# A change to a kernel

A Trainium2 kernel in raw Bass. Each change is traced through the code before it is run; then its result is given, and at the end why.

## The inputs

From the reference program:

~~~python
kernel_name = 'mk_adaln_ffn_d1_seqx_r4_e41378'
_drawn_inputs = setup_inputs
def setup_inputs(seed: int=0):
    np.random.seed(seed)
    _w = jnp.asarray
    def _rec_inputs():
        import jax
        import jax.numpy as jnp
        _rk = jax.random.key(seed)
        x = -7.109e-05 + 0.9999 * jax.random.normal(jax.random.fold_in(_rk, 1), (128, 64, 1024), jnp.float32)
        _lenS = 64 - jax.random.randint(jax.random.fold_in(_rk, 7), (128,), 0, max(1, 64 // 4) + 1, jnp.int32)
        _lenS2 = 64 - jax.random.randint(jax.random.fold_in(_rk, 8), (128,), 0, max(1, 64 // 4) + 1, jnp.int32)
        itok_B_0_15 = jax.random.randint(jax.random.fold_in(_rk, 11), (128,), 0, 16, jnp.int32)
        return (x, itok_B_0_15)
    x, itok_B_0_15 = _rec_inputs()
    def _L0_cond_setup():
        import jax, jax.numpy as jnp
        import numpy as np
        NUM_CONDITIONS = 16
        IN_CH = 64
        OUT_CH = 64
        B = 64
        T = 1024
        key = jax.random.key(seed)
        k_x, k_w, k_c = jax.random.split(key, 3)
        x = jax.random.normal(k_x, (B, IN_CH, T), dtype=jnp.float32)
        bound = float(np.sqrt(6.0 / IN_CH))
        weights = jax.random.uniform(k_w, (NUM_CONDITIONS, IN_CH, OUT_CH), dtype=jnp.float32, minval=-bound, maxval=bound)
        condition = jax.random.randint(k_c, (B,), 0, NUM_CONDITIONS, dtype=jnp.int64)
        return {'x': x, 'weights': weights, 'condition': condition}
    _L0_cond_all = _L0_cond_setup()
    _L0_cond_in = {k: v for k, v in _L0_cond_all.items() if k in ('weights',)}
    del _L0_cond_all
    def _L0_ffn_setup():
        import jax, jax.numpy as jnp
        import numpy as np
        FP8_MAX = 448.0
        EPS = 1e-12
        key = jax.random.key(seed)
        k1, k2 = jax.random.split(key)
        x = jax.random.normal(k1, (4, 512, 1024), dtype=jnp.float32)
        weight = jax.random.normal(k2, (1024, 1024), dtype=jnp.float32) * 0.02
        bias = jnp.zeros((1024,), dtype=jnp.float32)
        return {'x': x, 'weight': weight, 'bias': bias}
    _L0_ffn_all = _L0_ffn_setup()
    _L0_ffn_in = {k: v for k, v in _L0_ffn_all.items() if k in ('weight', 'bias')}
    del _L0_ffn_all
    return {'x': x, 'itok_B_0_15': itok_B_0_15, 'L0_cond_weights': _L0_cond_in['weights'], 'L0_ffn_weight': _L0_ffn_in['weight'], 'L0_ffn_bias': _L0_ffn_in['bias']}
def setup_inputs(seed=0):
    import zlib
    import numpy as np
    out = dict(_drawn_inputs(seed))
    spreads = {'L0_ffn_bias': (0.0, 0.1)}
    factors = {}
    for name, (base, spread) in spreads.items():
        noise = np.random.default_rng([zlib.crc32(name.encode()), seed]).standard_normal(out[name].shape)
        drawn = base * np.exp(spread * noise) if base else spread * noise
        out[name] = jnp.asarray(drawn.astype(out[name].dtype))
    for name, factor in factors.items():
        out[name] = (out[name] * factor).astype(out[name].dtype)
    return out
~~~

## The kernel

This version passes the check below.

~~~python
import concourse.bass as bass
from concourse import mybir
from contextlib import ExitStack
F32 = mybir.dt.float32
F16 = mybir.dt.float16
I16 = mybir.dt.int16
I32 = mybir.dt.int32
ALU = mybir.AluOpType
ACT = mybir.ActivationFunctionType
AX_X = mybir.AxisListType.X
P = 128
BANK = 512
Q_MAX = 448.0
EPS = 1e-12
RING = 8
SELS = 4
SLOTS = 49
TRANSIT = 5
HOLD = 6
def adaln_ffn_kernel(nc: bass.Bass, x, x_half, cond, cond_w, ffn_wt, ffn_b, out):
    B, C, T = x.shape
    D = C
    NCOND = cond_w.shape[1] // D
    _, O = ffn_wt.shape
    PAIRS = B * C // P
    TC = T // P
    HALVES = O // BANK
    TURNS = PAIRS // RING
    GROUPS = PAIRS // SELS
    assert 2 * C == P and NCOND * D == T and T == 2 * BANK and O == HALVES * BANK and TC == 8 and PAIRS == 64
    x_rows = x.rearrange("b c t -> (b c) t")
    out_rows = out.rearrange("b c t -> (b c) t")
    LAST = PAIRS - RING
    PLACED = LAST - 1
    IN_PSUM = (PAIRS - 3, PAIRS - 2, PAIRS - 1)
    spilled = [13 + 8 * k // 3 for k in range(14)]
    flipped = list(range(4, 48, 8))
    kept = [p for p in range(PLACED) if p not in spilled and p not in flipped]
    N_SPILL = len(spilled)
    assert len(kept) + len(flipped) == SLOTS - RING and not set(spilled) & set(flipped)
    W_AT = SLOTS - TC
    W_SCALE_AT = 34
    W_GROUP = 9
    def w_max_at(c):
        return 14 + 2 * c
    def w_clip_at(c):
        return 38 + 2 * c
    def w_free_at(c):
        return 38 + 4 * (c // 2)
    def place_first():
        free = [(0, slot, None) for slot in range(RING, W_AT)]
        free += [(w_free_at(c), W_AT + c, PAIRS + c) for c in range(TC)]
        slot_of, before = {}, {}
        for p in range(PLACED):
            taken = min((f for f in free if f[0] <= p), key=lambda f: f[:2])
            free.remove(taken)
            slot_of[p], before[p] = taken[1:]
            if p in spilled:
                free.append((p + HOLD, taken[1], p))
        return slot_of, before
    slot_of, before = place_first()
    def x_slot(p):
        return SLOTS if p == PAIRS - 1 else p % RING
    def y_slot(p):
        return slot_of[p] if p < PLACED else p % RING
    N_X = 2
    AHEAD = 2
    CYCLE = 16
    CYCLE_AT = AHEAD + 1 + CYCLE
    order = [PAIRS - 3, PAIRS - 2, PLACED, PAIRS - 1] + list(range(PLACED + 1, PAIRS - len(IN_PSUM))) + kept + spilled
    for k, p in enumerate(flipped):
        order.insert(20 + 7 * k, p)
    flip_steps = [order.index(p) for p in flipped]
    emptied = [n for n in range(CYCLE_AT - 1, PAIRS) if order[n] in kept]
    back_at = [emptied[j * len(emptied) // N_SPILL] for j in range(N_SPILL)]
    FLIP_ROUND = 11
    FLIP_TURN = 8
    def rounds(n):
        return sum(k not in flip_steps for k in range(n + 1))
    in_x_q = [n for n in range(PAIRS) if n not in flip_steps and n != AHEAD]
    def y_before(n):
        return n if n == AHEAD else n - 1
    def result_before(n):
        return n - 3 if AHEAD < n <= AHEAD + 2 else n - CYCLE if n >= CYCLE_AT else None
    def x_slot2(n):
        if n < N_X:
            return x_slot(order[n])
        return y_slot2(y_before(n)) if result_before(n) is None else x_slot2(result_before(n))
    def y_slot2(n):
        return y_slot2(back_at[spilled.index(order[n])]) if order[n] in spilled else y_slot(order[n])
    def x_count(p):
        return p // RING + (p % RING > 0)
    LAST_PARTS = [slice(0, BANK), slice(BANK, BANK + BANK // 2), slice(BANK + BANK // 2, O)]
    FIRST_PIECES = [(0, 1), (1, 3), (3, TC)]
    with ExitStack() as ctx:
        def sb(name, shape, dt):
            return ctx.enter_context(nc.sbuf_tensor(name, shape, dt))
        def sem(name):
            return ctx.enter_context(nc.semaphore(name))
        slots = sb("slots", [P, SLOTS + 1, T], F32)
        w_qt = sb("w_qt", [P, TC, O], F16)
        w_sel = sb("w_sel", [P, SELS, P], F32)
        x_q = sb("x_q", [P, 2, T], I16)
        cond_in = sb("cond_in", [1, B], I32)
        w_max = sb("w_max", [P, TC], F32)
        y_max = sb("y_max", [P, PAIRS + 1], F32)
        part_max = sb("part_max", [P, 2], F32)
        all_max = sb("all_max", [P, 2], F32)
        scale = sb("scale", [P, 2], F32)
        scal = sb("scal", [P, 3], F32)
        y_dram = nc.dram_tensor("y_dram", [N_SPILL * P, T], F32)
        bias = slots[:, SLOTS, :]
        w_all = slots[:, SLOTS, :].rearrange("p (k d) -> p k d", k=NCOND)
        consts = x_q[:, :, :].rearrange("p b t -> p (b t)").bitcast(F32)
        ident = consts[:, 0:P]
        ones = consts[:, P:2 * P]
        cond_raw = consts[0:1, 2 * P:2 * P + B].bitcast(I32)
        x_q_ahead = w_sel[:, :, :].rearrange("p q d -> p (q d)").bitcast(I16)
        w_pair = consts[:, 3 * P:4 * P]
        def x_q_of(n):
            return x_q_ahead if n == AHEAD else x_q[:, in_x_q.index(n) % 2, :]
        def turned(k):
            return slots[:, y_slot2(flip_steps[k]), 0:BANK].bitcast(F16)
        def w_raw(c):
            return slots[:, W_AT + c, :]
        def w_int(c):
            return w_qt[:, c, :].bitcast(I16)
        ps_y = ctx.enter_context(nc.psum_tensor("ps_y", [P, 2, T], F32))
        ps_o = ctx.enter_context(nc.psum_tensor("ps_o", [P, 2, O], F32))
        last_quarter = ps_y[:, 0, 0:BANK // 2]
        max_rows = ps_o[:, 0, 0:P]
        unread = ps_o[:, 0, BANK:]
        def y_at(p):
            return ps_o[:, 1, :] if p == IN_PSUM[0] else ps_y[:, p % 2, :]
        s_cond = sem("cond_ready")
        s_wcond = sem("cond_w_loaded")
        s_wload = [sem(f"w_loaded{c}") for c in range(TC)]
        s_xload = [sem(f"x_loaded{r}") for r in range(RING)]
        s_spill = [sem(f"y_spilled{r}") for r in range(TRANSIT)]
        s_xback = [sem(f"x_loaded_again{r}") for r in range(RING)]
        s_yback = [sem(f"y_back{r}") for r in range(4)]
        s_stored = [sem(f"out_stored{r}") for r in range(RING)]
        s_zero = sem("consts_zeroed")
        s_ones = sem("ones_ready")
        s_const = sem("consts_ready")
        s_sel = sem("w_sel_ready")
        s_bias = sem("bias_loaded")
        s_chain = sem("dve_chain")
        s_part = sem("max_of_each_partition")
        s_rows = sem("max_in_all_rows")
        s_scal = sem("scales_ready")
        s_wint = sem("w_rounded")
        s_wclip = sem("w_clipped")
        s_round = sem("y_rounded")
        s_biased = sem("x_plus_bias_ready")
        s_xq = sem("x_q_ready")
        s_xhalf = {p: [sem(f"x{p}_loaded{h}") for h in range(2)] for p in (0, PAIRS - 1)}
        s_yfirst = sem("last_y_first_half_done")
        s_rfirst = sem("first_pieces_rounded")
        s_xqfirst = sem("first_pieces_of_x_q_ready")
        s_flround = sem("flipped_y_rounded")
        s_flclip = sem("flipped_y_clipped")
        s_turned = [sem(f"flipped_y_turned{k}") for k in range(len(flipped))]
        s_warm = sem("array_kept_busy")
        s_y = sem("y_done")
        s_yred = sem("y_reduced")
        s_ycopy = sem("y_copied")
        s_main = sem("product_done")
        s_fin = sem("out_ready")
        block = ctx.enter_context(nc.Block())
        @block.sync
        def _(sp):
            def load_x(p):
                if p in s_xhalf:
                    for h in range(2):
                        half_t = slice(h * BANK, (h + 1) * BANK)
                        sp.dma_start(slots[:, x_slot(p), half_t], x_rows[p * P:(p + 1) * P, half_t]
                                     ).then_inc(s_xhalf[p][h], 16)
                    return
                rows = x_half[flipped.index(p)] if p in flipped else x_rows[p * P:(p + 1) * P, :]
                sp.dma_start(slots[:, p % RING, :], rows).then_inc(s_xload[p % RING], 16)
            def spill(p):
                sp.wait_ge(s_ycopy, 2 + p + 1)
                j = spilled.index(p)
                sp.dma_start(y_dram[j * P:(j + 1) * P, :], slots[:, y_slot(p), :]).then_inc(s_spill[j % TRANSIT], 16)
            sp.dma_start(slots[:, SLOTS, :], cond_w).then_inc(s_wcond, 16)
            for p in range(RING):
                load_x(p)
            for p in range(LAST):
                sp.wait_ge(s_y, RING + p + 1)
                if p < PLACED:
                    load_x(p + RING)
                if p - 1 in spilled:
                    spill(p - 1)
                if p % 3 == 0 and p // 3 < TC:
                    c = p // 3
                    sp.dma_start(w_raw(c), ffn_wt[c * P:(c + 1) * P, :]).then_inc(s_wload[c], 16)
            def load_again(n):
                m = result_before(n)
                if m is None:
                    sp.wait_ge(s_round, rounds(y_before(n)))
                else:
                    sp.wait_ge(s_stored[m % RING], 16 * (m // RING + 1))
                sp.dma_start(slots[:, x_slot2(n), :], x_rows[order[n] * P:(order[n] + 1) * P, :]
                             ).then_inc(s_xback[n % RING], 16)
            def store(n):
                sp.wait_ge(s_fin, 2 + n + 1)
                sp.dma_start(out_rows[order[n] * P:(order[n] + 1) * P, :], slots[:, x_slot2(n), :]
                             ).then_inc(s_stored[n % RING], 16)
            def y_back(j):
                sp.wait_ge(s_round, rounds(back_at[j]))
                sp.dma_start(slots[:, y_slot2(back_at[j]), :], y_dram[j * P:(j + 1) * P, :]).then_inc(s_yback[j % 4], 16)
            sp.wait_ge(s_sel, PAIRS)
            load_x(PAIRS - 1)
            sp.wait_ge(s_y, RING + PAIRS)
            sp.dma_start(bias, ffn_b.rearrange("(a o) -> a o", a=1).broadcast_to([P, O])).then_inc(s_bias, 16)
            load_again(AHEAD)
            loaded = AHEAD + 1
            for n in range(PAIRS - 1):
                if n < AHEAD:
                    store(n)
                ahead = n + 3 if n + 3 < CYCLE_AT else n + 6
                while loaded <= min(ahead, PAIRS - 1):
                    load_again(loaded)
                    loaded += 1
                if n >= AHEAD:
                    store(n)
                if n in back_at:
                    y_back(back_at.index(n))
            for k, part in enumerate(LAST_PARTS):
                sp.wait_ge(s_fin, 2 + PAIRS + k)
                sp.dma_start(out_rows[order[PAIRS - 1] * P:(order[PAIRS - 1] + 1) * P, part],
                             slots[:, x_slot2(PAIRS - 1), part]).then_inc(s_stored[RING - 1], 16)
            for r in range(RING):
                sp.wait_ge(s_stored[r], 16 * (TURNS + (r == RING - 1) * (len(LAST_PARTS) - 1)))
        @block.gpsimd
        def _(pool):
            pool.memset(w_sel[:, :, :], 0.0).then_inc(s_zero, 1)
            pool.memset(ident, 0.0).then_inc(s_zero, 1)
            pool.wait_ge(s_zero, 2)
            pool.affine_select(out=ident, in_=ident, compare_op=ALU.not_equal, fill=1.0, base=0,
                               pattern=[[-1, P]], channel_multiplier=1).then_inc(s_const, 1)
            def select(group, first=False, flip=False, chunks=()):
                for q in range(SELS):
                    if q % 2 == 0:
                        _, idx = nc.values_load_multi_w_load_instructions(
                            cond_in[0:1, bass.ds((group * SELS + q) * 2, 4)], engines=[mybir.EngineType.Pool],
                            min_val=0, max_val=NCOND - 1,
                            skip_runtime_bounds_check_because="cond_in is clamped to the table's range")
                    if first and q == 0:
                        pool.wait_ge(s_wcond, 16)
                    pool.wait_ge(s_y, group * SELS + (RING - SELS + q + 1))
                    for h in range(2):
                        for g in range(2):
                            if g == h or (flip and q == 0):
                                rows, cols = slice(g * C, (g + 1) * C), slice(h * D, (h + 1) * D)
                                block_w = w_all[rows, bass.ds(idx[2 * (q % 2) + h], 1), :].rearrange("p a d -> p (a d)")
                                last = pool.tensor_copy(w_pair[rows, cols] if flip and q == 0 else w_sel[rows, q, cols],
                                                        block_w)
                    last.then_inc(s_sel, 1)
                    if chunks and q % 2 == 1:
                        pool.wait_ge(s_sel, group * SELS + q + 1)
                        round_w(chunks[q // 2])
                        pool.wait_ge(s_wint, 1 + chunks[q // 2] + 1)
            def round_w(c):
                pool.wait_ge(s_wint, 1 + c)
                pool.tensor_scalar(w_int(c), w_raw(c), scal[:, 0:1], 0.0, ALU.mult, ALU.add).then_inc(s_wint, 1)
            pool.wait_ge(s_const, 1)
            pool.wait_ge(s_cond, 17)
            select(0, first=True)
            with pool.Fori(0, (W_GROUP - 1) // 2) as two:
                select(two * 2 + 1, flip=True)
                select(two * 2 + 2)
            pool.sem_inc(s_wint, 1)
            pool.wait_ge(s_scal, 1)
            for k in range(TC // 2):
                group = W_GROUP + k
                select(group, flip=group * SELS in flipped, chunks=(2 * k, 2 * k + 1))
            with pool.Fori(W_GROUP + TC // 2, GROUPS) as group:
                select(group)
        @block.tensor
        def _(pe):
            pe.sem_inc(s_y, RING)
            pe.sem_inc(s_main, 2)
            def spread_max(col):
                pe.wait_ge(s_part, col + 1)
                pe.matmul(max_rows, part_max[:, col:col + 1].broadcast_to([P, P]), ident, start=True, stop=True
                          ).then_inc(s_rows, 1)
            def keep_busy(count):
                for _ in range(count):
                    last = pe.matmul(unread, w_qt[:, 0, 0:P], w_qt[:, 0, BANK:], start=True, stop=True)
                return last
            def y_of(p):
                pe.wait_ge(s_sel, p + 1)
                if p not in IN_PSUM:
                    pe.wait_ge(s_ycopy, p + 1)
                elif p > IN_PSUM[0]:
                    pe.wait_ge(s_ycopy, 2 + IN_PSUM[0])
                if p not in s_xhalf:
                    pe.wait_ge(s_xload[p % RING], 16 * x_count(p))
                if p in flipped:
                    for g in range(2):
                        for h in range(2):
                            rows, cols = slice(g * C, (g + 1) * C), slice(h * D, (h + 1) * D)
                            last = pe.matmul(y_at(p)[cols, g * BANK:(g + 1) * BANK], w_pair[rows, cols],
                                             slots[rows, p % RING, h * BANK:(h + 1) * BANK], start=True, stop=True,
                                             tile_position=(g * C, h * D))
                    last.then_inc(s_y, 1)
                    return
                for c in range(TC):
                    if p in s_xhalf and c % (TC // 2) == 0:
                        pe.wait_ge(s_xhalf[p][c // (TC // 2)], 16)
                    last = pe.matmul(y_at(p)[:, c * P:(c + 1) * P], slots[:, x_slot(p), c * P:(c + 1) * P],
                                     w_sel[:, p % SELS, :], start=True, stop=True)
                    if p == PAIRS - 1 and c == TC // 2 - 1:
                        last.then_inc(s_yfirst, 1)
                last.then_inc(s_y, 1)
            pe.wait_ge(s_ones, 1)
            for _ in range(10):
                pe.matmul(unread[:, 0:P], ones, ones, start=True, stop=True)
            pe.wait_ge(s_const, 1)
            for p in range(PAIRS - 1):
                if p == W_SCALE_AT:
                    spread_max(0)
                y_of(p)
            pe.wait_ge(s_wclip, TC)
            y_of(PAIRS - 1)
            keep_busy(5)
            spread_max(1)
            keep_busy(6).then_inc(s_warm, 1)
            def product_half(buf, n, c, weights):
                half_out = slice(n * BANK, (n + 1) * BANK)
                return pe.matmul(ps_o[:, buf, half_out], weights[:, c * P:(c + 1) * P].bitcast(F16),
                                 w_qt[:, c, half_out], start=(c == 0), stop=(c == TC - 1))
            def product_waits(n):
                pe.wait_ge(s_fin, n + 1)
                if n in flip_steps:
                    pe.wait_ge(s_turned[flip_steps.index(n)], 16)
                else:
                    pe.wait_ge(s_xq, rounds(n))
            def product(n):
                product_waits(n)
                weights = turned(flip_steps.index(n)) if n in flip_steps else x_q_of(n)
                for c in range(TC):
                    for half in range(HALVES):
                        last = product_half(n % 2, half, c, weights)
                last.then_inc(s_main, 1)
            pe.wait_ge(s_warm, 1)
            for c in range(TC):
                for k, (first, end) in enumerate(FIRST_PIECES):
                    if c == first and end < TC:
                        pe.wait_ge(s_xqfirst, k + 1)
                    if c == first and end == TC:
                        pe.wait_ge(s_xq, 1)
                for n in range(HALVES):
                    last = product_half(0, n, c, x_q_of(0))
            last.then_inc(s_main, 1)
            for n in range(1, PAIRS - 1):
                product(n)
            product_waits(PAIRS - 1)
            for c in range(TC):
                last = product_half(1, 0, c, x_q_of(PAIRS - 1))
            last.then_inc(s_main, 1)
            for part, bank in zip(LAST_PARTS[1:], (ps_o[:, 1, LAST_PARTS[1]], last_quarter)):
                for c in range(TC):
                    last = pe.matmul(bank, x_q_of(PAIRS - 1)[:, c * P:(c + 1) * P].bitcast(F16),
                                     w_qt[:, c, part], start=(c == 0), stop=(c == TC - 1))
                last.then_inc(s_main, 1)
        @block.scalar
        def _(act):
            act.dma_start(cond_raw, cond.rearrange("(a b) -> a b", a=1)).then_inc(s_cond, 16)
            act.sem_inc(s_ycopy, 2)
            for p in range(IN_PSUM[0]):
                slot = y_slot(p)
                gone = before.get(p)
                if gone in spilled:
                    j = spilled.index(gone)
                    act.wait_ge(s_spill[j % TRANSIT], 16 * (j // TRANSIT + 1))
                    act.wait_ge(s_yred, 2 + gone + 1)
                elif gone is not None:
                    act.wait_ge(s_wint, 1 + gone - PAIRS + 1)
                act.wait_ge(s_y, RING + p + 1)
                act.activation(slots[:, slot, :], ps_y[:, p % 2, :], ACT.Copy).then_inc(s_ycopy, 1)
            def round_y(n, y):
                if n in in_x_q[2:]:
                    act.wait_ge(s_main, 2 + in_x_q[in_x_q.index(n) - 2] + 1)
                act.activation(x_q_of(n), y, ACT.Copy, scale=scal[:, 1:2]).then_inc(s_round, 1)
            act.wait_ge(s_scal, 2)
            for n in range(PAIRS):
                if n == 0:
                    for first, end in FIRST_PIECES:
                        piece = slice(first * P, end * P)
                        act.activation(x_q[:, 0, piece], y_at(order[0])[:, piece], ACT.Copy, scale=scal[:, 1:2]
                                       ).then_inc(s_round if end == TC else s_rfirst, 1)
                elif order[n] in IN_PSUM:
                    round_y(n, y_at(order[n]))
                elif n not in flip_steps:
                    if order[n] in spilled:
                        j = spilled.index(order[n])
                        act.wait_ge(s_yback[j % 4], 16 * (j // 4 + 1))
                    round_y(n, slots[:, y_slot2(n), :])
                if n + FLIP_ROUND in flip_steps:
                    k = flip_steps.index(n + FLIP_ROUND)
                    if k == 0:
                        act.wait_ge(s_main, 2 + AHEAD + 1)
                    else:
                        act.wait_ge(s_turned[k - 1], 16)
                    act.activation(x_q_ahead, slots[:, y_slot2(flip_steps[k]), :], ACT.Copy, scale=scal[:, 1:2]
                                   ).then_inc(s_flround, 1)
                if n + FLIP_TURN in flip_steps:
                    k = flip_steps.index(n + FLIP_TURN)
                    act.wait_ge(s_flclip, k + 1)
                    act.dma_start_transpose(turned(k).rearrange("p (c q) -> p c q", c=TC), x_q_ahead.bitcast(F16)
                                            ).then_inc(s_turned[k], 16)
        @block.vector
        def _(dve):
            done = [0]
            def link(ins):
                done[0] += 1
                ins.then_inc(s_chain, 1)
                dve.wait_ge(s_chain, done[0])
            def scales(col):
                dve.wait_ge(s_rows, col + 1)
                link(dve.tensor_reduce(all_max[:, col:col + 1], max_rows, axis=AX_X, op=ALU.max))
                link(dve.tensor_scalar(scale[:, col:col + 1], all_max[:, col:col + 1], 1.0 / Q_MAX, EPS,
                                       ALU.mult, ALU.max))
                dve.reciprocal(scal[:, col:col + 1], scale[:, col:col + 1]).then_inc(s_scal, 1)
            dve.memset(ones, 1.0).then_inc(s_ones, 1)
            dve.sem_inc(s_yred, 2)
            dve.sem_inc(s_fin, 2)
            dve.wait_ge(s_cond, 16)
            dve.tensor_scalar(cond_in[:, :], cond_raw, 0.0, float(NCOND - 1), ALU.max, ALU.min).then_inc(s_cond, 1)
            def reduce_y(p, y):
                dve.tensor_reduce(y_max[:, p:p + 1], y, axis=AX_X, op=ALU.max, apply_absolute_value=True
                                  ).then_inc(s_yred, 1)
            for p in range(IN_PSUM[0]):
                dve.wait_ge(s_ycopy, 2 + p + 1)
                reduce_y(p, slots[:, y_slot(p), :])
                for c in range(TC):
                    if w_max_at(c) == p:
                        dve.wait_ge(s_wload[c], 16)
                        link(dve.tensor_reduce(w_max[:, c:c + 1], w_raw(c), axis=AX_X, op=ALU.max,
                                               apply_absolute_value=True))
                if p == w_max_at(TC):
                    dve.tensor_reduce(part_max[:, 0:1], w_max[:, :], axis=AX_X, op=ALU.max).then_inc(s_part, 1)
                if p == W_SCALE_AT - 1:
                    scales(0)
                for c in range(TC):
                    if w_clip_at(c) == p:
                        dve.wait_ge(s_wint, 1 + c + 1)
                        dve.tensor_scalar(w_qt[:, c, :], w_int(c), -Q_MAX, Q_MAX, ALU.max, ALU.min
                                          ).then_inc(s_wclip, 1)
            for p in IN_PSUM[:-1]:
                dve.wait_ge(s_y, RING + p + 1)
                reduce_y(p, y_at(p))
            p = IN_PSUM[-1]
            for h in range(2):
                if h == 0:
                    dve.wait_ge(s_yfirst, 1)
                else:
                    dve.wait_ge(s_y, RING + p + 1)
                dve.tensor_reduce(y_max[:, p + h:p + h + 1], y_at(p)[:, h * BANK:(h + 1) * BANK], axis=AX_X,
                                  op=ALU.max, apply_absolute_value=True).then_inc(s_yred, 1)
            dve.wait_ge(s_yred, 2 + PAIRS + 1)
            dve.tensor_reduce(part_max[:, 1:2], y_max[:, :], axis=AX_X, op=ALU.max).then_inc(s_part, 1)
            scales(1)
            dve.tensor_tensor(scal[:, 2:3], scale[:, 0:1], scale[:, 1:2], ALU.mult).then_inc(s_scal, 1)
            dve.wait_ge(s_scal, 3)
            def clip(n):
                dve.wait_ge(s_round, rounds(n))
                dve.tensor_scalar(x_q_of(n).bitcast(F16), x_q_of(n), -Q_MAX, Q_MAX, ALU.max, ALU.min
                                  ).then_inc(s_xq, 1)
            def add_bias(n):
                if n >= N_X:
                    dve.wait_ge(s_xback[n % RING], 16 * (n // RING + (n % RING >= N_X)))
                xn = slots[:, x_slot2(n), :]
                dve.tensor_tensor(xn, xn, bias, ALU.add).then_inc(s_biased, 1)
            def finish(n, part=slice(0, O), more=0, product=None):
                dve.wait_ge(s_main, n + 3 + more)
                dve.wait_ge(s_biased, n + 1)
                xn = slots[:, x_slot2(n), part]
                product = ps_o[:, n % 2, part] if product is None else product
                dve.scalar_tensor_tensor(xn, product, scal[:, 2:3], xn, ALU.mult, ALU.add).then_inc(s_fin, 1)
            for k, (first, end) in enumerate(FIRST_PIECES):
                piece = slice(first * P, end * P)
                if end == TC:
                    dve.wait_ge(s_round, 1)
                else:
                    dve.wait_ge(s_rfirst, k + 1)
                dve.tensor_scalar(x_q[:, 0, piece].bitcast(F16), x_q[:, 0, piece], -Q_MAX, Q_MAX, ALU.max, ALU.min
                                  ).then_inc(s_xq if end == TC else s_xqfirst, 1)
            clip(1)
            dve.wait_ge(s_bias, 16)
            add_bias(0)
            for n in range(PAIRS - 2):
                finish(n)
                if n + 2 not in flip_steps:
                    clip(n + 2)
                add_bias(n + 1)
                if n + FLIP_ROUND in flip_steps:
                    dve.wait_ge(s_flround, flip_steps.index(n + FLIP_ROUND) + 1)
                    dve.tensor_scalar(x_q_ahead.bitcast(F16), x_q_ahead, -Q_MAX, Q_MAX, ALU.max, ALU.min
                                      ).then_inc(s_flclip, 1)
            add_bias(PAIRS - 1)
            finish(PAIRS - 2)
            for k, part in enumerate(LAST_PARTS):
                finish(PAIRS - 1, part, k, last_quarter if k == 2 else None)
def kernel(x, itok_B_0_15, L0_cond_weights, L0_ffn_weight, L0_ffn_bias):
    import numpy as np
    import concourse.bacc as bacc
    from concourse.bass_utils import run_bass_kernel_spmd
    by_c = np.asarray(L0_cond_weights).transpose(1, 0, 2).reshape(L0_cond_weights.shape[1], -1)
    pairs = np.asarray(x).reshape(-1, 2, x.shape[1], 2, x.shape[2] // 2)[4:48:8]
    x_half = pairs.transpose(0, 3, 2, 1, 4).reshape(len(pairs), 2 * x.shape[1], x.shape[2])
    inputs = {"x": x, "x_half": x_half, "cond": itok_B_0_15, "cond_w": np.concatenate([by_c, by_c]),
              "ffn_wt": np.asarray(L0_ffn_weight).T, "ffn_b": L0_ffn_bias}
    nc = bacc.Bacc("TRN2", target_bir_lowering=False, num_devices=1, dynamic_dma_scratch_size=512)
    arrays, args = {}, []
    for name, a in inputs.items():
        a = np.ascontiguousarray(a)
        arrays[f"in_{name}"] = a
        args.append(nc.dram_tensor(f"in_{name}", a.shape, mybir.dt.from_np(a.dtype), kind="ExternalInput").ap())
    out = nc.dram_tensor("out", arrays["in_x"].shape, F32, kind="ExternalOutput").ap()
    adaln_ffn_kernel(nc, *args, out)
    result = run_bass_kernel_spmd(nc, [arrays], core_ids=[0])
    return result.results[0]["out"]
~~~

## The check

Each version is built for the chip and then run in the instruction-level simulator with its race detector on. The run must end, and the outputs must be finite and agree with the reference within bounds. A version can fail by a data race, a semaphore race, a deadlock, NaN or inf, wrong values, a read of memory that it has not written, or a refusal by the build. The simulator fills memory that was never written with NaN and refuses most reads of bytes that still belong to an earlier tile.

## Change 1, to the kernel above

~~~diff
--- before.py
+++ after.py
@@ -32,14 +32,21 @@
     out_rows = out.rearrange("b c t -> (b c) t")
     LAST = PAIRS - RING
     PLACED = LAST - 1
-    IN_PSUM = (PAIRS - 3, PAIRS - 2, PAIRS - 1)
-    spilled = [13 + 8 * k // 3 for k in range(14)]
-    flipped = list(range(4, 48, 8))
-    kept = [p for p in range(PLACED) if p not in spilled and p not in flipped]
+    IN_PSUM = (LAST, LAST + 1, PAIRS - 1)
+    spilled = [5, 12, 19, 26, 28, 29, 30, 33, 35, 38, 41, 42, 45, 47]
+    flipped = [PLACED] + list(range(LAST + 2, PAIRS - 1))
+    copied = [p for p in range(PAIRS) if p not in IN_PSUM]
+    kept = [p for p in copied if p not in spilled and p not in flipped]
     N_SPILL = len(spilled)
-    assert len(kept) + len(flipped) == SLOTS - RING and not set(spilled) & set(flipped)
+    assert len(kept) + len(flipped) == SLOTS - 2 and not set(spilled) & set(flipped)
+    def copies(p):
+        return sum(k <= p for k in copied)
+    LAST_SEL = 52
+    FLIP_W = 5
+    selected = list(range(PLACED + 1)) + [PAIRS - 1] + list(range(PLACED + 1, PAIRS - 1))
     W_AT = SLOTS - TC
-    W_SCALE_AT = 34
+    W_AT_PAIR = (2, 5, 8, 9, 15, 17, 20, 22)
+    W_SCALE_AT = 33
     W_GROUP = 9
     def w_max_at(c):
         return 14 + 2 * c
@@ -67,7 +74,7 @@
     AHEAD = 2
     CYCLE = 16
     CYCLE_AT = AHEAD + 1 + CYCLE
-    order = [PAIRS - 3, PAIRS - 2, PLACED, PAIRS - 1] + list(range(PLACED + 1, PAIRS - len(IN_PSUM))) + kept + spilled
+    order = [IN_PSUM[0], IN_PSUM[1], kept[0], IN_PSUM[2]] + kept[1:] + spilled
     for k, p in enumerate(flipped):
         order.insert(20 + 7 * k, p)
     flip_steps = [order.index(p) for p in flipped]
@@ -116,7 +123,7 @@
         ones = consts[:, P:2 * P]
         cond_raw = consts[0:1, 2 * P:2 * P + B].bitcast(I32)
         x_q_ahead = w_sel[:, :, :].rearrange("p q d -> p (q d)").bitcast(I16)
-        w_pair = consts[:, 3 * P:4 * P]
+        w_pair = consts[:, 3 * P:(3 + FLIP_W) * P].rearrange("p (k d) -> p k d", k=FLIP_W)
         def x_q_of(n):
             return x_q_ahead if n == AHEAD else x_q[:, in_x_q.index(n) % 2, :]
         def turned(k):
@@ -125,13 +132,14 @@
             return slots[:, W_AT + c, :]
         def w_int(c):
             return w_qt[:, c, :].bitcast(I16)
-        ps_y = ctx.enter_context(nc.psum_tensor("ps_y", [P, 2, T], F32))
-        ps_o = ctx.enter_context(nc.psum_tensor("ps_o", [P, 2, O], F32))
-        last_quarter = ps_y[:, 0, 0:BANK // 2]
-        max_rows = ps_o[:, 0, 0:P]
-        unread = ps_o[:, 0, BANK:]
+        ps = ctx.enter_context(nc.psum_tensor("ps", [P, 4, T], F32))
+        last_quarter = ps[:, 3, 0:BANK // 2]
+        max_rows = [ps[:, buf, 0:P] for buf in (2, 0)]
+        unread = [ps[:, buf, BANK:] for buf in (2, 0)]
         def y_at(p):
-            return ps_o[:, 1, :] if p == IN_PSUM[0] else ps_y[:, p % 2, :]
+            return ps[:, 2 + IN_PSUM.index(p) if p in IN_PSUM[:2] else p % 2, :]
+        def product_at(n):
+            return ps[:, 2 * (n % 2), :]
         s_cond = sem("cond_ready")
         s_wcond = sem("cond_w_loaded")
         s_wload = [sem(f"w_loaded{c}") for c in range(TC)]
@@ -180,7 +188,7 @@
                 rows = x_half[flipped.index(p)] if p in flipped else x_rows[p * P:(p + 1) * P, :]
                 sp.dma_start(slots[:, p % RING, :], rows).then_inc(s_xload[p % RING], 16)
             def spill(p):
-                sp.wait_ge(s_ycopy, 2 + p + 1)
+                sp.wait_ge(s_ycopy, 2 + copies(p))
                 j = spilled.index(p)
                 sp.dma_start(y_dram[j * P:(j + 1) * P, :], slots[:, y_slot(p), :]).then_inc(s_spill[j % TRANSIT], 16)
             sp.dma_start(slots[:, SLOTS, :], cond_w).then_inc(s_wcond, 16)
@@ -192,8 +200,8 @@
                     load_x(p + RING)
                 if p - 1 in spilled:
                     spill(p - 1)
-                if p % 3 == 0 and p // 3 < TC:
-                    c = p // 3
+                if p in W_AT_PAIR:
+                    c = W_AT_PAIR.index(p)
                     sp.dma_start(w_raw(c), ffn_wt[c * P:(c + 1) * P, :]).then_inc(s_wload[c], 16)
             def load_again(n):
                 m = result_before(n)
@@ -240,26 +248,35 @@
             pool.wait_ge(s_zero, 2)
             pool.affine_select(out=ident, in_=ident, compare_op=ALU.not_equal, fill=1.0, base=0,
                                pattern=[[-1, P]], channel_multiplier=1).then_inc(s_const, 1)
-            def select(group, first=False, flip=False, chunks=()):
+            def place_w(p, h):
+                cols = slice(h * D, (h + 1) * D)
+                if p in flipped:
+                    return slice(0, P), w_pair[:, flipped.index(p) % FLIP_W, cols]
+                rows = slice(h * C, (h + 1) * C)
+                return rows, w_sel[rows, p % SELS, cols]
+            def indices(pairs):
+                _, idx = nc.values_load_multi_w_load_instructions(
+                    cond_in[0:1, bass.ds(pairs * 4, 4)], engines=[mybir.EngineType.Pool], min_val=0, max_val=NCOND - 1,
+                    skip_runtime_bounds_check_because="cond_in is clamped to the table's range")
+                return idx
+            def take(p, idx):
+                for h in range(2):
+                    rows, place = place_w(p, h)
+                    last = pool.tensor_copy(place, w_all[rows, bass.ds(idx[2 * (p % 2) + h], 1), :]
+                                            .rearrange("p a d -> p (a d)"))
+                last.then_inc(s_sel, 1)
+            def select(group, first=False, chunks=()):
                 for q in range(SELS):
                     if q % 2 == 0:
-                        _, idx = nc.values_load_multi_w_load_instructions(
-                            cond_in[0:1, bass.ds((group * SELS + q) * 2, 4)], engines=[mybir.EngineType.Pool],
-                            min_val=0, max_val=NCOND - 1,
-                            skip_runtime_bounds_check_because="cond_in is clamped to the table's range")
+                        idx = indices(group * (SELS // 2) + q // 2)
                     if first and q == 0:
                         pool.wait_ge(s_wcond, 16)
                     pool.wait_ge(s_y, group * SELS + (RING - SELS + q + 1))
-                    for h in range(2):
-                        for g in range(2):
-                            if g == h or (flip and q == 0):
-                                rows, cols = slice(g * C, (g + 1) * C), slice(h * D, (h + 1) * D)
-                                block_w = w_all[rows, bass.ds(idx[2 * (q % 2) + h], 1), :].rearrange("p a d -> p (a d)")
-                                last = pool.tensor_copy(w_pair[rows, cols] if flip and q == 0 else w_sel[rows, q, cols],
-                                                        block_w)
-                    last.then_inc(s_sel, 1)
+                    take(q, idx)
                     if chunks and q % 2 == 1:
                         pool.wait_ge(s_sel, group * SELS + q + 1)
+                        if chunks[0] == 0 and q == 1:
+                            pool.wait_ge(s_scal, 1)
                         round_w(chunks[q // 2])
                         pool.wait_ge(s_wint, 1 + chunks[q // 2] + 1)
             def round_w(c):
@@ -268,41 +285,49 @@
             pool.wait_ge(s_const, 1)
             pool.wait_ge(s_cond, 17)
             select(0, first=True)
-            with pool.Fori(0, (W_GROUP - 1) // 2) as two:
-                select(two * 2 + 1, flip=True)
-                select(two * 2 + 2)
+            with pool.Fori(1, W_GROUP) as group:
+                select(group)
             pool.sem_inc(s_wint, 1)
-            pool.wait_ge(s_scal, 1)
             for k in range(TC // 2):
-                group = W_GROUP + k
-                select(group, flip=group * SELS in flipped, chunks=(2 * k, 2 * k + 1))
-            with pool.Fori(W_GROUP + TC // 2, GROUPS) as group:
-                select(group)
+                select(W_GROUP + k, chunks=(2 * k, 2 * k + 1))
+            for p in selected[LAST_SEL:]:
+                idx = indices(p // 2)
+                done = selected.index(p)
+                if (p in flipped) != (selected[done - 1] in flipped):
+                    pool.wait_ge(s_sel, done)
+                if p in flipped:
+                    k = flipped.index(p)
+                    if k >= FLIP_W:
+                        pool.wait_ge(s_y, RING + flipped[k - FLIP_W] + 1)
+                else:
+                    user = max(n for n in range(p) if n % SELS == p % SELS and n not in flipped)
+                    pool.wait_ge(s_y, RING + user + 1)
+                take(p, idx)
         @block.tensor
         def _(pe):
             pe.sem_inc(s_y, RING)
             pe.sem_inc(s_main, 2)
             def spread_max(col):
                 pe.wait_ge(s_part, col + 1)
-                pe.matmul(max_rows, part_max[:, col:col + 1].broadcast_to([P, P]), ident, start=True, stop=True
+                pe.matmul(max_rows[col], part_max[:, col:col + 1].broadcast_to([P, P]), ident, start=True, stop=True
                           ).then_inc(s_rows, 1)
             def keep_busy(count):
                 for _ in range(count):
-                    last = pe.matmul(unread, w_qt[:, 0, 0:P], w_qt[:, 0, BANK:], start=True, stop=True)
+                    last = pe.matmul(unread[1], w_qt[:, 0, 0:P], w_qt[:, 0, BANK:], start=True, stop=True)
                 return last
             def y_of(p):
-                pe.wait_ge(s_sel, p + 1)
-                if p not in IN_PSUM:
-                    pe.wait_ge(s_ycopy, p + 1)
-                elif p > IN_PSUM[0]:
-                    pe.wait_ge(s_ycopy, 2 + IN_PSUM[0])
+                pe.wait_ge(s_sel, selected.index(p) + 1)
+                if p in copied or p == PAIRS - 1:
+                    pe.wait_ge(s_ycopy, copies(p - 1) + 1)
+                elif p == IN_PSUM[0]:
+                    pe.wait_ge(s_scal, 1)
                 if p not in s_xhalf:
                     pe.wait_ge(s_xload[p % RING], 16 * x_count(p))
                 if p in flipped:
                     for g in range(2):
                         for h in range(2):
                             rows, cols = slice(g * C, (g + 1) * C), slice(h * D, (h + 1) * D)
-                            last = pe.matmul(y_at(p)[cols, g * BANK:(g + 1) * BANK], w_pair[rows, cols],
+                            last = pe.matmul(y_at(p)[cols, g * BANK:(g + 1) * BANK], w_pair[rows, flipped.index(p) % FLIP_W, cols],
                                              slots[rows, p % RING, h * BANK:(h + 1) * BANK], start=True, stop=True,
                                              tile_position=(g * C, h * D))
                     last.then_inc(s_y, 1)
@@ -317,7 +342,7 @@
                 last.then_inc(s_y, 1)
             pe.wait_ge(s_ones, 1)
             for _ in range(10):
-                pe.matmul(unread[:, 0:P], ones, ones, start=True, stop=True)
+                pe.matmul(unread[0][:, 0:P], ones, ones, start=True, stop=True)
             pe.wait_ge(s_const, 1)
             for p in range(PAIRS - 1):
                 if p == W_SCALE_AT:
@@ -325,12 +350,14 @@
                 y_of(p)
             pe.wait_ge(s_wclip, TC)
             y_of(PAIRS - 1)
+            pe.wait_ge(s_ycopy, 2 + len(copied))
+            pe.wait_ge(s_yred, 2 + PAIRS - 1)
             keep_busy(5)
             spread_max(1)
             keep_busy(6).then_inc(s_warm, 1)
             def product_half(buf, n, c, weights):
                 half_out = slice(n * BANK, (n + 1) * BANK)
-                return pe.matmul(ps_o[:, buf, half_out], weights[:, c * P:(c + 1) * P].bitcast(F16),
+                return pe.matmul(product_at(buf)[:, half_out], weights[:, c * P:(c + 1) * P].bitcast(F16),
                                  w_qt[:, c, half_out], start=(c == 0), stop=(c == TC - 1))
             def product_waits(n):
                 pe.wait_ge(s_fin, n + 1)
@@ -361,7 +388,7 @@
             for c in range(TC):
                 last = product_half(1, 0, c, x_q_of(PAIRS - 1))
             last.then_inc(s_main, 1)
-            for part, bank in zip(LAST_PARTS[1:], (ps_o[:, 1, LAST_PARTS[1]], last_quarter)):
+            for part, bank in zip(LAST_PARTS[1:], (product_at(1)[:, LAST_PARTS[1]], last_quarter)):
                 for c in range(TC):
                     last = pe.matmul(bank, x_q_of(PAIRS - 1)[:, c * P:(c + 1) * P].bitcast(F16),
                                      w_qt[:, c, part], start=(c == 0), stop=(c == TC - 1))
@@ -370,7 +397,7 @@
         def _(act):
             act.dma_start(cond_raw, cond.rearrange("(a b) -> a b", a=1)).then_inc(s_cond, 16)
             act.sem_inc(s_ycopy, 2)
-            for p in range(IN_PSUM[0]):
+            for p in copied:
                 slot = y_slot(p)
                 gone = before.get(p)
                 if gone in spilled:
@@ -380,7 +407,7 @@
                 elif gone is not None:
                     act.wait_ge(s_wint, 1 + gone - PAIRS + 1)
                 act.wait_ge(s_y, RING + p + 1)
-                act.activation(slots[:, slot, :], ps_y[:, p % 2, :], ACT.Copy).then_inc(s_ycopy, 1)
+                act.activation(slots[:, slot, :], y_at(p), ACT.Copy).then_inc(s_ycopy, 1)
             def round_y(n, y):
                 if n in in_x_q[2:]:
                     act.wait_ge(s_main, 2 + in_x_q[in_x_q.index(n) - 2] + 1)
@@ -421,7 +448,7 @@
                 dve.wait_ge(s_chain, done[0])
             def scales(col):
                 dve.wait_ge(s_rows, col + 1)
-                link(dve.tensor_reduce(all_max[:, col:col + 1], max_rows, axis=AX_X, op=ALU.max))
+                link(dve.tensor_reduce(all_max[:, col:col + 1], max_rows[col], axis=AX_X, op=ALU.max))
                 link(dve.tensor_scalar(scale[:, col:col + 1], all_max[:, col:col + 1], 1.0 / Q_MAX, EPS,
                                        ALU.mult, ALU.max))
                 dve.reciprocal(scal[:, col:col + 1], scale[:, col:col + 1]).then_inc(s_scal, 1)
@@ -433,9 +460,13 @@
             def reduce_y(p, y):
                 dve.tensor_reduce(y_max[:, p:p + 1], y, axis=AX_X, op=ALU.max, apply_absolute_value=True
                                   ).then_inc(s_yred, 1)
-            for p in range(IN_PSUM[0]):
-                dve.wait_ge(s_ycopy, 2 + p + 1)
-                reduce_y(p, slots[:, y_slot(p), :])
+            for p in range(PAIRS - 1):
+                if p in copied[:-1]:
+                    dve.wait_ge(s_ycopy, 2 + copies(p))
+                    reduce_y(p, slots[:, y_slot(p), :])
+                else:
+                    dve.wait_ge(s_y, RING + p + 1)
+                    reduce_y(p, y_at(p))
                 for c in range(TC):
                     if w_max_at(c) == p:
                         dve.wait_ge(s_wload[c], 16)
@@ -450,9 +481,6 @@
                         dve.wait_ge(s_wint, 1 + c + 1)
                         dve.tensor_scalar(w_qt[:, c, :], w_int(c), -Q_MAX, Q_MAX, ALU.max, ALU.min
                                           ).then_inc(s_wclip, 1)
-            for p in IN_PSUM[:-1]:
-                dve.wait_ge(s_y, RING + p + 1)
-                reduce_y(p, y_at(p))
             p = IN_PSUM[-1]
             for h in range(2):
                 if h == 0:
@@ -479,7 +507,7 @@
                 dve.wait_ge(s_main, n + 3 + more)
                 dve.wait_ge(s_biased, n + 1)
                 xn = slots[:, x_slot2(n), part]
-                product = ps_o[:, n % 2, part] if product is None else product
+                product = product_at(n)[:, part] if product is None else product
                 dve.scalar_tensor_tensor(xn, product, scal[:, 2:3], xn, ALU.mult, ALU.add).then_inc(s_fin, 1)
             for k, (first, end) in enumerate(FIRST_PIECES):
                 piece = slice(first * P, end * P)
@@ -510,7 +538,7 @@
     import concourse.bacc as bacc
     from concourse.bass_utils import run_bass_kernel_spmd
     by_c = np.asarray(L0_cond_weights).transpose(1, 0, 2).reshape(L0_cond_weights.shape[1], -1)
-    pairs = np.asarray(x).reshape(-1, 2, x.shape[1], 2, x.shape[2] // 2)[4:48:8]
+    pairs = np.asarray(x).reshape(-1, 2, x.shape[1], 2, x.shape[2] // 2)[[55, 58, 59, 60, 61, 62]]
     x_half = pairs.transpose(0, 3, 2, 1, 4).reshape(len(pairs), 2 * x.shape[1], x.shape[2])
     inputs = {"x": x, "x_half": x_half, "cond": itok_B_0_15, "cond_w": np.concatenate([by_c, by_c]),
               "ffn_wt": np.asarray(L0_ffn_weight).T, "ffn_b": L0_ffn_bias}
~~~

### Trace

1. The diff in order.
   - Constants: `IN_PSUM` = (56, 57, 63), new `spilled`, `flipped` = 55, 58..62. New names are `copied`, `copies`, `selected`, `LAST_SEL`, `FLIP_W`, `W_AT_PAIR`; `W_SCALE_AT` is 33.
   - `order` starts 56, 57, kept[0], 63.
   - `w_pair` grows to 5 blocks in `consts`.
   - One PSUM tensor `ps` has 4 buffers of 2 banks. `max_rows` and `unread` become lists; `product_at` and `last_quarter` move.
   - SP: spill count and weight load points.
   - Pool: `select` split, `s_scal` wait moved, unrolled tail.
   - PE: waits of `y_of`, two waits before `keep_busy`.
   - ACT copies every pair in `copied`. DVE reduces 0..62 in one loop.
   - Host: `x_half` picks pairs 55, 58..62.

2. Counts. `copied` has 64-3 = 61 entries and `kept` has 61-14-6 = 41, so 41+6 = 47 = `SLOTS - 2` and the assert holds. `order` has 4+40+14 = 58 entries and 6 inserts at 20, 27, 34, 41, 48, 55 make 64. Spilled pairs sit at steps 49..54 and 56..63.

3. Does `place_first` ever find nothing free? Slots 8..40 serve p=0..32. Then p=33..39 take the slots of 5, 12, 19, 26, 28, 29, 30, and 40, 41 take W0, W1. p=42, 43 take those of 33, 35; 44, 45 W2, W3; 46 that of 38; 47, 48 W4, W5; 49, 50 those of 41, 42; 51, 52 W6, W7; 53, 54 those of 45 (free at 51) and 47 (free at 53). Every free time has passed, and the 55 placements fit exactly.

4. Slots 0..7. `load_x(p + RING)` ends at p=54 with x62 in slot 6. x56 and x57 stay in 0 and 1, which `x_slot2(0)` and `x_slot2(1)` name. y55 goes to 7 and y58..y62 to 2..6, each copy behind `s_y` of its own pair, so its x has been read. Kept y occupy 8..48. Step 3's x uses slot 0 after its store, step 4's slot 1, step 5's slot 9 (y1, rounded), and from 19 on the result slots of n-16. Returned y lands at steps 18..48 that are kept, whose slots no x takes. No overlap.

5. Spill semaphores. j=0 (pair 5) and j=5 (pair 29) share `s_spill[0]`, and ACT waits for 16 only at p=33. Can j=5 meet that wait? Both DMAs may already have been issued. The Trainium skill's DMA page warns that two DMAs in flight on one semaphore can fill a count early. The closest reuse is j=3 (pair 26) and j=8 (pair 35): ACT waits for j=3 at p=36, after j=8 may have been issued. Nine pairs separate the copies, against 13 before. A doubt remains here, although both are issued by SP and the earlier one starts nine pair times ahead.

6. Selection. Groups 0, 1..8 and 9..12 cover pairs 0..51; the tail does 52, 53, 54, 55, 63, 56..62, matching `selected[52:]`. `indices(p // 2)` starts at condition 4*(p//2), and `idx[2 * (p % 2) + h]` picks the pair's two. In groups, (group*2 + q//2)*4 is 8*group + 2q for even q, the old offset.

7. Weight reuse. Pair 52 waits for y48 (`s_y` 57), 56 for y52, 57 for y53. Pair 63 takes `w_sel` block 3, last used by 51, and waits for `s_y` 60. Pair 62 reuses `w_pair` block 0 and waits for y55 by `s_y` 64. Where the kind changes, `s_sel` is awaited, ordering completions. `s_sel` values are 56 for pair 55, 57 for 63, 58 for 56.

8. `w_pair` ends at column 8*128 = 1024, the end of `consts`; `cond_raw` ends at 384. A flipped copy writes W_h on all 128 rows, while `cond_w` holds both copies. Output `[cols, g * BANK...]` gets W_h of half g, and different row tiles go to different banks. The host list equals `flipped`. Values hold.

9. Scale chain. DVE reduces `w_max` at p=30, PE spreads before y33, DVE waits at p=32. Pool reaches chunk 0 after pair 37, needing `s_y` 42 (y33), then awaits `s_scal`; PE needs only `s_part` there. Chunk 7 needs y47, before DVE wants it at 52. The last weight load is at 22 and its maximum at 28. No cycle found.

10. PSUM reuse. For p=58, `copies(57)+1` = 57 means 55 copies done, through 54, the last in buffer 0. For 59 it is 56 copies, through 55. For 62 it is 59 copies, through 60; for 63 it is 60 copies, through 61. Correction for 62: `copies(61)` = 60, so 61 is awaited, meaning 59 copies, which end at 60; the buffer is free. y56 enters buffer 2 after `s_scal` 1, hence after `max_rows[0]` was read. y57 has buffer 3 alone.

11. Last pair in buffer 0. `if p in copied[:-1]` is false for 62, so DVE reads `y_at(62)` after `s_y` 71, and ACT's copy reads the same two banks after the same count. Both only read, so bytes cannot change under either. The Trainium skill's PSUM page, however, says a ScalarE read beside a VectorE read in one bank and quadrant raises a collision on silicon. Nothing orders these two. Whether the simulator's detector counts two reads is not decided by printed lines; the values in a read-read pair are order independent. This stays the main doubt.

12. After that, PE waits for `s_ycopy` 63 (all 61) and `s_yred` 65 (all 63 reductions) before `keep_busy` writes buffer 0, so both readers of y62 are finished. Reading `max_rows[1]` is in bank 0 while `unread[1]` is in bank 1. `s_yred` then reaches 67, as awaited.

13. Products. Product 0 in buffer 0 follows the scale reads. Product 1 in buffer 2 needs `s_xq` 2, so y56 was rounded. y63 in buffer 1 is never overwritten. `last_quarter` lies in buffer 3, whose y57 was rounded at step 1, and is a separate bank from the third quarter.

14. Weighing. Slots, counts, selection and waits all close. The riskiest new access is the double read of y62. Later writes to those banks are closed by `pe.wait_ge(s_ycopy, 2 + len(copied))` and its neighbour on `s_yred`, and the two reads conflict only if the detector treats read-read as a bank conflict. The shared spill semaphore is a smaller doubt. The forecast is a pass, with a real chance of B.

Verdict before the run: it passes the check (chance of passing: 62 in 100).

### Result

The version failed with a data race.

~~~text
PsumBankConflict: PSUM bank conflict (core 0): Activation READ(ps) and the earlier DVE READ(ps) both use PSUM bank 0, partitions 0-31, and nothing orders them: the earlier instruction is DVE instruction #85 and engine Activation is only synchronized with DVE instructions through #67.
Prior Instruction I-3854 : DVE TensorReduce wait:S[y_done]>=71 out=[dt.float32@y_max_set+62:[[65, 128], [1, 1]]] in=[dt.float32@ps_set:[[4096, 128], [1, 1024]]] op=AluOpType.max axis=AxisListType.X apply_absolute_value=True  update:S[y_reduced]++1
Current Instruction I-3520 : ACT Activation wait:S[y_done]>=71 out=[dt.float32@slots_set+6144:[[51200, 128], [1, 1024]]] in=[dt.float32@ps_set:[[4096, 128], [1, 1024]], 0, 1, 0] func=ActivationFunctionType.Copy  update:S[y_copied]++1
~~~

## Trying a fix

Step 11 already found this fault: DVE's `TensorReduce` into `y_max_set+62` and ACT's `Activation` copy both read `ps` bank 0 once `S[y_done]>=71` holds. DVE instruction #85 lies past #67, the last one ACT is synchronized with. Reducing the copied y62 removes one reader.

~~~diff
--- before.py
+++ after.py
@@ -462,5 +462,5 @@
                                   ).then_inc(s_yred, 1)
             for p in range(PAIRS - 1):
-                if p in copied[:-1]:
+                if p in copied:
                     dve.wait_ge(s_ycopy, 2 + copies(p))
                     reduce_y(p, slots[:, y_slot(p), :])
~~~

For p=62 DVE now waits for `s_ycopy` 63, which ACT's last copy reaches without needing DVE's reduction, and reads slot 6. No wait cycle or `s_yred` total changes. Slot 6 is rewritten only after the second scale. Pairs 56, 57 and 63 are read by ACT only after `s_scal` 2. Remaining risk lies in the products and slot reuse after this point, which the failed run did not reach; their counts close on a recount. Chance of passing: 87 in 100.

The patched version passed the check.

The passing run confirms that the patched version is accepted; it was not run on a chip. The patch cures the fault: for pair 62, DVE waits for `s_ycopy` 63 and reads slot 6, so y62 in PSUM has one reader. It gives up the direct read of y62 and the overlap of its reduction with ACT's copy. The order could also run the other way, with ACT's copy behind that reduction.

## Why change 1 failed

The rule is that two engines may not access one PSUM bank and quadrant at once, read against read included. It comes from the message and the Trainium skill's PSUM page, which reports the error and wrong data for overlapping readers, so a chip could be harmed too whenever the two reads overlap. Before the change, DVE reduced each copied pair from its SBUF slot after `s_ycopy`, and ACT read pairs in `IN_PSUM` only after `s_scal` 2.

The trace in hindsight. Step 11 found the pair, the shared count and the missing order, then discounted them. It said "bytes cannot change under either" and "the values in a read-read pair are order independent", and left the checker's view open. The same PSUM page it cited says that colliding reads return wrong data and that ScalarE-read with VectorE-read raises the error. Taken at its word, that warning gave the failure before the run. Step 14 was false where it said that the two reads conflict only if the detector treats them so, since the chip itself raises the error. It also leaned on the later `s_ycopy` and `s_yred` waits on PE, which do not order these two reads against each other.

Step 5's shared `s_spill` semaphores stand unchanged in the patched version. The simulator did not object to them there, which settles nothing about the chip.

To carry over. When a change lets two engines access the same PSUM bank and quadrant, look for a wait that orders the two accesses, even when both are reads. By the PSUM page, ScalarE and VectorE reads of one bank and quadrant collide if they overlap in time, even though neither writes and even at different columns.
